# A change to a kernel

A Trainium2 kernel in Tile. Each change is traced through the code before it is run; then its result is given, and at the end why.

## The inputs

From the reference program:

~~~python
kernel_name = 'mk_sandwich_d1_jaxref_r8_b0f2b5'
~~~

The reference program's inputs, by name, type and shape:

~~~text
L0_attn_x: float32 [8, 256, 256]
L0_attn_Wq: float32 [256, 256]
L0_attn_Wk: float32 [256, 64]
L0_attn_Wv: float32 [256, 64]
L0_attn_Wo: float32 [256, 256]
L0_attn_b_out: float32 [256]
L0_ffn_w_router: float32 [8, 256]
L0_ffn_wg: float32 [8, 640, 256]
L0_ffn_wu: float32 [8, 640, 256]
L0_ffn_wd: float32 [8, 256, 640]
L0_ffn_sg: float32 [2, 640, 256]
L0_ffn_su: float32 [2, 640, 256]
L0_ffn_sd: float32 [2, 256, 640]
~~~

## The kernel

This version passes the check below. Parts that the changes do not touch are left out, as marked.

~~~python
from contextlib import ExitStack
import concourse.bass as bass
import concourse.tile as tile
from concourse import mybir
from concourse.bass import ts
from concourse.masks import make_identity
from concourse._compat import with_exitstack
F32 = mybir.dt.float32
F32R = mybir.dt.float32r
BF16 = mybir.dt.bfloat16
I32 = mybir.dt.int32
AF = mybir.ActivationFunctionType
ALU = mybir.AluOpType
AX = mybir.AxisListType
PSUM = bass.MemoryType.PSUM
P = 128
EPS = 1e-5
NEG = -1e30
HD = 8
HB = 32
SHIFT = 96
EB = 256
@with_exitstack
def attn_moe_kernel(
    ctx: ExitStack,
    tc: tile.TileContext,
    x: bass.AP,
    wq: bass.AP,
    wk: bass.AP,
    wv: bass.AP,
    wo: bass.AP,
    b_out: bass.AP,
    wr: bass.AP,
    shared: bass.AP,
    routed: bass.AP,
    rope: bass.AP,
    out: bass.AP,
):
    nc = tc.nc
    B, T, D = x.shape
    KC = D // P
    TT = T // P
    NT = B * TT
    NH = D // HD
    NSEL = routed.shape[0] // P
    WR = routed.shape[1]
    I = WR // 3 // KC
    IC = I // P
    WS = shared.shape[1]
    IS = WS // 3 // KC
    ISC = IS // P
    G = 4
    NKV = NH // G
    NK = NKV * HD
    NC = NKV // G
    J = 3
    NS = -(-NKV // J)
    KR = SHIFT + 2 * J
    QSCALE = HD**-0.5
    FT = 4
    NTOK = NT * P
    ET = EB // P
    RW = 4
    NBLK = (2 * NTOK - NSEL) // EB + NSEL
    const = ctx.enter_context(tc.tile_pool(name="const", bufs=1))
    keep = ctx.enter_context(tc.tile_pool(name="keep", bufs=1))
    dram = ctx.enter_context(
        tc.tile_pool(name="dram", bufs=1, space=bass.MemoryType.DRAM)
    )
    small = ctx.enter_context(tc.tile_pool(name="small", bufs=4))
    shared_pool = ctx.enter_context(tc.tile_pool(name="shared", bufs=1))
    ps_mm = ctx.enter_context(tc.tile_pool(name="ps_mm", bufs=5, space=PSUM))
    ps_tp = ctx.enter_context(tc.tile_pool(name="ps_tp", bufs=2, space=PSUM))
    ps_av = ctx.enter_context(tc.tile_pool(name="ps_av", bufs=1, space=PSUM))
    early = ExitStack()
    aconst = early.enter_context(tc.tile_pool(name="aconst", bufs=1))
    work = early.enter_context(tc.tile_pool(name="work", bufs=2))
    xs = keep.tile([P, NT, D], F32, name="xs")
    records = keep.tile([P, NT, 2, RW], I32, name="records")
    rows = dram.tile([NTOK, D], F32, name="rows")
    slots = dram.tile([NSEL * NTOK, RW], I32, name="slots")
    results = dram.tile([2 * NTOK + P, D], F32, name="results")
    shared_out = dram.tile([NTOK, D], F32, name="shared_out")
    ident = const.tile([P, P], F32, name="ident")
    make_identity(nc, ident)
    def load_x(b):
        nc.sync.dma_start(
            out=xs[:, ts(b, TT), :], in_=x[b].rearrange("(t p) d -> p t d", p=P)
        )
    load_x(0)
    wqkv = aconst.tile([P, KC, D + 2 * NK], F32, name="wqkv")
    for w, lo, n in ((wq, 0, D), (wk, D, NK), (wv, D + NK, NK)):
        nc.scalar.dma_start(
            out=wqkv[:, :, lo : lo + n], in_=w.rearrange("(k p) n -> p k n", p=P)
        )
    ropes = aconst.tile([P, 2, TT, HD], F32, name="ropes")
# ... lines 97 to 99 left out
    wo_sb = aconst.tile([P, KC, D], F32, name="wo_sb")
    nc.scalar.dma_start(out=wo_sb, in_=wo.rearrange("(k p) n -> p k n", p=P))
    bias = aconst.tile([P, D], F32, name="bias")
    nc.scalar.dma_start(out=bias, in_=b_out.partition_broadcast(P))
    wr_sb = const.tile([P, KC, NSEL], F32, name="wr_sb")
    nc.scalar.dma_start(out=wr_sb, in_=wr)
    mask = aconst.tile([P, P], BF16, name="mask")
    nc.gpsimd.memset(mask, 0.0)
    nc.gpsimd.affine_select(
        out=mask,
        in_=mask,
        pattern=[[-1, P]],
        compare_op=ALU.is_ge,
        fill=NEG,
        base=0,
        channel_multiplier=1,
    )
    ident_b = aconst.tile([P, P], BF16, name="ident_b")
    nc.vector.tensor_copy(ident_b, ident)
    ident_r = aconst.tile([P, P], F32R, name="ident_r")
    nc.vector.tensor_copy(ident_r, ident)
    order = const.tile([P, NSEL], F32, name="order")
    for e in range(NSEL):
        nc.gpsimd.memset(order[:, e : e + 1], float(NSEL - e))
    ones = const.tile([P, P], BF16, name="ones")
    before = const.tile([P, P], BF16, name="before")
    nc.gpsimd.memset(ones, 1.0)
    nc.gpsimd.affine_select(
        out=before,
        in_=ones,
        pattern=[[1, P]],
        compare_op=ALU.is_gt,
        fill=0.0,
        base=0,
        channel_multiplier=-1,
    )
    upto = const.tile([P, NSEL, NSEL], F32, name="upto")
    nc.gpsimd.memset(upto, 1.0)
    nc.gpsimd.affine_select(
        out=upto,
        in_=upto,
        pattern=[[1, NSEL], [-1, NSEL]],
        compare_op=ALU.is_ge,
        fill=0.0,
        base=0,
        channel_multiplier=0,
    )
    def counter(name, n, step, by_partition=0):
        i = const.tile([P, n], I32, name=f"{name}_i")
        nc.gpsimd.iota(i, pattern=[[step, n]], base=0, channel_multiplier=by_partition)
        f = const.tile([P, n], F32, name=name)
        nc.vector.tensor_copy(f, i)
        return f
    region0 = counter("region0", NSEL, NTOK)
    fills = counter("fills", NTOK // EB, EB)
    blocks = counter("blocks", NBLK, 1)
    cum = const.tile([P, NT + 1, NSEL], BF16, name="cum")
    nc.vector.memset(cum[:, 0, :], 0.0)
    place1 = aconst.tile([P, J, 1], F32, name="place1")
    nc.gpsimd.memset(place1[SHIFT:P], 1.0)
    for sign, base in ((1, 0), (-1, 1)):
        nc.gpsimd.affine_select(
            out=place1[SHIFT:P],
            in_=place1[SHIFT:P],
            pattern=[[-2 * sign, J], [0, 1]],
            compare_op=ALU.is_ge,
            fill=0.0,
            base=base,
            channel_multiplier=sign,
        )
    qAs, ksts, v_aug = [], [], []
    for i in range(3):
        t = aconst.tile([P, NS * G, T], F32R, name=f"qA_{i}")
        nc.vector.memset(t[:, (NS - 1) * G :, :].bitcast(F32), 0.0)
        qAs.append(t)
        t = aconst.tile([P, NKV, T], F32R, name=f"kst_{i}")
        nc.vector.memset(t[0:SHIFT].bitcast(F32), 0.0)
        for k0 in range(0, NKV, J):
            n = min(J, NKV - k0)
            nc.scalar.copy(
                t[SHIFT:P, k0 : k0 + n, :], place1[SHIFT:P, 0:n, :].to_broadcast([P - SHIFT, n, T])
            )
        ksts.append(t)
    for i in range(3 * TT):
        t = aconst.tile([P, NKV, 32], F32, name=f"v_aug{i}")
# ... lines 185 to 187 left out
    half = const.tile([P, FT], F32, name="half")
    nc.gpsimd.memset(half, -0.5)
    ws_sb = const.tile([P, WS], F32, name="ws_sb")
    per = NSEL * NTOK // P
    unused = aconst.tile([P, per, RW], I32, name="unused")
    nc.gpsimd.memset(unused, 0)
    nc.gpsimd.iota(
        unused[:, :, 1], pattern=[[0, per]], base=2 * NTOK, channel_multiplier=1
    )
    nc.gpsimd.memset(records, 0)
    nc.gpsimd.iota(
        records[:, :, :, 0], pattern=[[P, NT], [0, 2]], base=0, channel_multiplier=1
    )
    nc.gpsimd.iota(
        records[:, :, :, 1], pattern=[[2, NT], [1, 2]], base=0, channel_multiplier=2 * NT
    )
    def moments(mv, i, src):
        st = small.tile([P, 6], F32, tag="st", name="st")
        nc.vector.bn_stats(st, src)
        nc.vector.bn_aggr(mv[:, i, :], st)
    def rstd(mv, n):
        r = small.tile([P, n], F32, tag=f"rstd{n}", name="r")
        nc.gpsimd.tensor_scalar(r, mv[:, :, 1], EPS, None, ALU.add)
        nc.gpsimd.tensor_tensor(r, r, half[:, 0:n], ALU.pow)
        return r
    def normed(dst, src, mv, r, i):
        nc.vector.tensor_scalar(
            dst, src, mv[:, i, 0:1], r[:, i : i + 1], ALU.subtract, ALU.mult
        )
    timeline = []
    def at(when, step, *args):
        timeline.append((when, len(timeline), step, args))
    held = {}
    def clear_slots():
        nc.scalar.dma_start(out=slots.rearrange("(p r) c -> p r c", p=P), in_=unused)
    def load_shared():
        nc.scalar.dma_start(out=ws_sb, in_=shared)
    def norm1(b):
        mv = small.tile([P, TT, 2], F32, tag="mv1", name=f"mv1_{b}", bufs=2)
        for tt in range(TT):
            moments(mv, tt, xs[:, b * TT + tt, :])
        r = rstd(mv, TT)
        for tt in range(TT):
            xn = work.tile([P, D], F32, tag="xn", name=f"xn{b}_{tt}")
            normed(xn, xs[:, b * TT + tt, :], mv, r, tt)
            held["xn", b, tt] = xn
    def transposed(b, tt):
        xn = held.pop(("xn", b, tt))
        pt = ps_tp.tile([P, KC, P], F32, tag="tp", name=f"pxn{b}_{tt}")
        for k in range(KC):
            nc.tensor.transpose(pt[:, k, :], xn[:, ts(k, P)], ident)
        xnT = work.tile([P, KC, P], F32, tag="xnT", name=f"xnT{b}_{tt}", bufs=1)
        nc.scalar.copy(xnT, pt)
        held["xnT", b, tt] = xnT
    NHK = (D + NK) // HD
    H2 = HD // 2
    def project(b, tt):
        xnT = held.pop(("xnT", b, tt))
        pq = ps_tp.tile([P, D + 2 * NK], F32, tag="tp", name=f"pq{b}_{tt}")
        for k in range(KC):
# ... lines 248 to 259 left out
        ra = work.tile([P, NHK, HD], F32, tag="ra", name=f"ra{b}_{tt}", bufs=1)
        rb = work.tile([P, NHK, HD], F32, tag="rb", name=f"rb{b}_{tt}", bufs=1)
        cos, sin = ropes[:, 0, tt, :], ropes[:, 1, tt, :]
        nc.vector.tensor_tensor(
            ra, heads, cos.unsqueeze(1).to_broadcast([P, NHK, HD]), ALU.mult
        )
        for to, of in ((0, H2), (H2, 0)):
            nc.vector.tensor_tensor(
                rb[:, :, to : to + H2],
                heads[:, :, of : of + H2],
                sin[:, to : to + H2].unsqueeze(1).to_broadcast([P, NHK, H2]),
                ALU.mult,
            )
        full = work.tile([P, NHK, HD], F32, tag="full", name=f"full{b}_{tt}")
        nc.gpsimd.tensor_tensor(full, ra, rb, ALU.add)
        qs = work.tile([P, NS * G, J * HB], F32R, tag="qs", name=f"qs{b}_{tt}", bufs=1)
        ks = work.tile([P, NKV * HB], F32R, tag="ks", name=f"ks{b}_{tt}")
        held["qs", b, tt] = full, qs, ks
    def split(b, tt, i):
        full, qs, ks = held["qs", b, tt]
        if i == 0:
            to = ks.rearrange("p (h b a d) -> p h b a d", b=2, a=2, d=HD)
            of = full[:, NH:, :].unsqueeze(2).to_broadcast([P, NKV, 2, HD])
            pairs = [(to[:, :, :, 0, :], to[:, :, :, 1, :], of)]
        else:
            c, b2 = divmod(i - 1, 2)
            n = heads_in(c)
            to = qs[:, ts(c, G), 0 : n * HB].rearrange(
                "p g (j a b d) -> p j g a b d", a=2, b=2, d=HD
            )
            of = full[:, c * J * G : (c * J + n) * G, :].rearrange(
                "p (j g) d -> p j g d", g=G
            )
            pairs = [(to[:, :, :, 0, b2, :], to[:, :, :, 1, b2, :], of)]
        for low, high, of in pairs:
            nc.gpsimd.tensor_copy(high, of)
            nc.gpsimd.tensor_tensor(low, of, high, ALU.subtract)
    def heads_in(c):
        return min(J, NKV - c * J)
    def keysT(b, tt):
        ks = held["qs", b, tt][2]
        if tt == 0:
            held["kA", b] = work.tile(
# ... lines 303 to 305 left out
        pt = ps_tp.tile([P, NS, P], F32, tag="tp", name=f"pkT{b}_{tt}")
# ... lines 307 to 315 left out
        whole = NKV // J
# ... lines 317 to 319 left out
    def keys_apart(b):
        kA, kst = held.pop(("kA", b)), ksts[b % 3]
        for j in range(J):
            n = len(range(j, NKV, J))
            part = slice(HB * j, HB * j + HB)
            nc.sync.dma_start(
                out=kst[part, j:NKV:J, :].bitcast(F32), in_=kA[part, 0:n, :].bitcast(F32)
            )
    def queriesT(b, tt, c):
        qs = held["qs", b, tt][1]
        n = heads_in(c) * HB
        pt = ps_tp.tile([P, G, P], F32, tag="tp", name=f"pqT{b}_{tt}_{c}")
# ... lines 332 to 340 left out
    def maxima_of(b, tt):
        width = (tt + 1) * P
        for c in range(NS):
            per = min(512 // width, heads_in(c))
            for k0 in range(0, heads_in(c), per):
                nk = min(per, heads_in(c) - k0)
                ng = 512 // (nk * width)
                for g0 in range(0, G, ng):
                    yield c, c * J + k0, nk, g0, ng
    def maxima(b, tt, c, k0, nk, g0, ng):
        qA, kst = qAs[b % 3], ksts[b % 3]
        if ("nmx", b, tt) not in held:
            held["nmx", b, tt] = small.tile(
# ... lines 354 to 357 left out
        sc = ps_mm.tile([P, ng, nk, width], F32, tag="mm", name="sc")
# ... lines 359 to 380 left out
    def split_shift(b, tt):
        nmx = held.pop(("nmx", b, tt))
        nhl = small.tile([P, NKV, 2, G], F32R, tag="nhl", name=f"nhl{b}_{tt}", bufs=2)
        nc.vector.tensor_copy(nhl[:, :, 1, :], nmx)
        nc.vector.tensor_tensor(nhl[:, :, 0, :], nmx, nhl[:, :, 1, :], ALU.subtract)
        held["nhl", b, tt] = nhl
    def shiftT(b, tt):
        nhl = held.pop(("nhl", b, tt))
        pm = ps_tp.tile([2 * NH, P], F32, tag="tp", name=f"pm{b}_{tt}")
# ... lines 390 to 396 left out
        nm = work.tile([2 * NH, P], F32R, tag="nm", name=f"nm{b}_{tt}")
# ... lines 398 to 405 left out
    def weights_of(b, kv, s, t):
        sc = ps_mm.tile([P, G, P], F32, tag="mm", name="scT")
# ... lines 408 to 414 left out
        e = work.tile([P, G, P], F32, tag="ex", name="ex", bufs=EX)
        nc.scalar.activation(e, sc, AF.Exp, scale=QSCALE)
# ... lines 417 to 427 left out
    def values(b, c, s, t):
        if s == 0:
            held["av", b, c, t] = ps_av.tile([P, 512], F32, tag="av", name=f"av{b}_{c}_{t}")
# ... lines 431 to 440 left out
        if s == t:
            avs = work.tile([P, 512], F32, tag="avs", name="avs")
            nc.vector.tensor_copy(avs, held.pop(("av", b, c, t)))
            held["avs", b, c, t] = avs
    def softmaxed(b, c, t):
        avs = held.pop(("avs", b, c, t))
        if c == 0:
            held["cx", b, t] = work.tile([P, D], F32, tag="cx", name=f"cx{b}_{t}", bufs=4)
        cx = held["cx", b, t]
        pt = ps_tp.tile([P, G, G, 32], F32, tag="tp", name="pav")
# ... lines 451 to 454 left out
        rs = small.tile([P, G, G], F32, tag="rs", name="rs")
# ... lines 456 to 464 left out
    def contextT(b, t):
        cx = held.pop(("cx", b, t))
        pt = ps_tp.tile([P, KC, P], F32, tag="tp", name=f"pcx{b}_{t}")
        for k in range(KC):
            nc.tensor.transpose(pt[:, k, :], cx[:, ts(k, P)], ident)
        cxT = work.tile([P, KC, P], F32, tag="cxT", name=f"cxT{b}_{t}")
        nc.scalar.copy(cxT, pt)
        held["cxT", b, t] = cxT
    def projected(b, t):
        cxT = held.pop(("cxT", b, t))
        py = ps_tp.tile([P, D], F32, tag="tp", name=f"py{b}_{t}")
# ... lines 476 to 483 left out
        if t == 0:
            held["y", b] = (
                work.tile([P, TT, D], F32, tag="y", name=f"y{b}", bufs=1),
                small.tile([P, TT, 2], F32, tag="mvy", name=f"mvy{b}", bufs=2),
# ... lines 488 to 491 left out
    def norm_y(g):
        y, mvy = held["y", g]
        r = rstd(mvy, TT)
        for i in range(TT):
            normed(y[:, i, :], y[:, i, :], mvy, r, i)
    def residual(g, i):
        y, n = held["y", g][0], g * TT + i
        nc.gpsimd.tensor_tensor(xs[:, n, :], xs[:, n, :], y[:, i, :], ALU.add)
    def norm2(g):
        del held["y", g]
        mv2 = small.tile([P, TT, 2], F32, tag="mv2", name=f"mv2_{g}", bufs=2)
# ... lines 503 to 505 left out
        xn = shared_pool.tile([P, TT, D], F32, tag="x2n", name=f"x2n{g}")
# ... lines 507 to 512 left out
    def tokensT(g, i):
        if i == 0:
            held["x2T", g] = shared_pool.tile(
                [P, KC, T], F32, tag="x2T", name=f"x2T{g}", bufs=3
            )
        pt = ps_tp.tile([P, KC, P], F32, tag="tp", name=f"px2{g}_{i}")
        for k in range(KC):
            nc.tensor.transpose(pt[:, k, :], held["x2n", g][:, i, ts(k, P)], ident)
        nc.scalar.copy(held["x2T", g][:, :, ts(i, P)], pt)
    def sel(name, n=NSEL):
        return small.tile([P, TT, n] if n else [P, TT], F32, tag=name, name=name, bufs=2)
    def wide(a):
        return a.unsqueeze(2).to_broadcast([P, TT, NSEL])
    def logits(g):
        pl = ps_tp.tile([P, TT, NSEL], F32, tag="tp", name=f"pl{g}")
# ... lines 528 to 537 left out
        nc.scalar.activation(s, pl, AF.Exp, scale=-1.0)
        held["s", g] = s
    def best(s, k):
        m, eq, pr, hot = sel(f"m{k}", 0), sel("eq"), sel("pr", 0), sel(f"hot{k}")
        nc.vector.tensor_reduce(m, s, AX.X, ALU.max)
        nc.vector.tensor_tensor(eq, s, wide(m), ALU.is_equal)
        nc.vector.tensor_tensor(
            eq, eq, order.unsqueeze(1).to_broadcast([P, TT, NSEL]), ALU.mult
        )
        nc.vector.tensor_reduce(pr, eq, AX.X, ALU.max)
        nc.vector.tensor_tensor(hot, eq, wide(pr), ALU.is_equal)
        return m, hot
    def choose(g):
        s = held.pop(("s", g))
        nc.vector.tensor_scalar_add(s, s, 1.0)
        nc.vector.reciprocal(s, s)
        m1, hot1 = best(s, 1)
        nc.vector.scalar_tensor_tensor(s, hot1, -2.0, s, ALU.mult, ALU.add)
        m2, hot2 = best(s, 2)
        chosen = small.tile([P, TT, NSEL], BF16, tag="chosen", name="chosen", bufs=2)
        nc.vector.tensor_tensor(chosen, hot1, hot2, ALU.add)
        for i in range(TT):
            n = g * TT + i
            nc.vector.tensor_tensor(
                cum[:, n + 1, :], cum[:, n, :], chosen[:, i, :], ALU.add
            )
        held["hot", g] = hot1, hot2, chosen
        den = sel("den", 0)
        nc.vector.tensor_tensor(den, m1, m2, ALU.add)
        nc.vector.reciprocal(den, den)
        for k, m in enumerate((m1, m2)):
            weight = sel(f"weight{k}", 0)
            nc.vector.tensor_tensor(weight, m, den, ALU.mult)
            held["weight", g, k] = weight
    def places(g):
        hot1, hot2, chosen = held.pop(("hot", g))
        place = ps_tp.tile([P, TT, NSEL], F32, tag="tp", name=f"place{g}")
        for i in range(TT):
# ... lines 576 to 583 left out
        nc.vector.tensor_tensor(
            row, place, region0.unsqueeze(1).to_broadcast([P, TT, NSEL]), ALU.add
        )
        for k, hot in enumerate((hot1, hot2)):
            to_row = sel("to_row")
            nc.vector.tensor_tensor(to_row, hot, row, ALU.mult)
            to = small.tile([P, TT], I32, tag=f"to{k}", name=f"to{k}", bufs=2)
            row_of = sel("row_of", 0)
            nc.vector.tensor_reduce(row_of, to_row, AX.X, ALU.add)
            nc.vector.tensor_copy(to, row_of)
            held["to", g, k] = to
    def scatter(g, i):
        n = g * TT + i
        for k in range(2):
# ... lines 598 to 600 left out
            )
            put = nc.gpsimd.indirect_dma_start(
                out=slots,
                out_offset=bass.IndirectOffsetOnAxis(
                    ap=held["to", g, k][:, i : i + 1], axis=0
                ),
                in_=record,
                in_offset=None,
            )
            tc.declare_no_dep(put.ins, group="slots", reason="slots differ")
            tc.add_to_no_dep_group("slots", put.ins)
    def parts(w, ic):
        n = ic * P * KC
        gate, up = (
            w[:, lo : lo + n].rearrange("p (k i) -> p k i", k=KC) for lo in (0, n)
        )
        return gate, up, w[:, 2 * n :].rearrange("p (i d) -> p i d", d=D)
    def gate_up(w, ic, i, xT):
        gate, up, _ = parts(w, ic)
        gu = ps_mm.tile([P, 2, EB], F32, tag="mm", name="gu")
        for half, m in enumerate((gate, up)):
            for k in range(KC):
                nc.tensor.matmul(
                    gu[:, half, :],
                    lhsT=m[:, k, ts(i, P)],
                    rhs=xT[:, k, :],
                    start=(k == 0),
                    stop=(k == KC - 1),
                )
        return gu
    def down(w, ic, act, t):
        po = ps_mm.tile([P, D], F32, tag="mm", name="po")
        d = parts(w, ic)[2]
        for k in range(ic):
            nc.tensor.matmul(
                po,
                lhsT=act[:, k, ts(t, P)],
                rhs=d[:, k, :],
                start=(k == 0),
                stop=(k == ic - 1),
            )
        return po
    def shared_gate_up(b, i):
        if i == 0:
            held["act", b] = shared_pool.tile([P, ISC, T], F32, tag="sact", name=f"sact{b}")
        x2T = held["x2T", b]
        gu = gate_up(ws_sb, ISC, i, x2T)
        th = shared_pool.tile([P, T], F32, tag="th", name="th", bufs=2)
        nc.scalar.activation(th, gu[:, 0, :], AF.Tanh, scale=0.5)
        nc.vector.scalar_tensor_tensor(th, th, 1.0, gu[:, 0, :], ALU.add, ALU.mult)
        nc.vector.scalar_tensor_tensor(
            held["act", b][:, i, :], th, 0.5, gu[:, 1, :], ALU.mult, ALU.mult
        )
    def shared_down(b, t):
        po = down(ws_sb, ISC, held["act", b], t)
        if b == B - 1:
            nc.vector.tensor_copy(acc[:, b * TT + t, :], po)
            return
        ya = shared_pool.tile([P, D], F32, tag="ya", name=f"ya{b}_{t}", bufs=2)
        nc.vector.tensor_copy(ya, po)
        by_tile = shared_out.rearrange("(p n) d -> p n d", n=NT)
        nc.sync.dma_start(out=by_tile[:, b * TT + t, :], in_=ya)
    def shared_back():
        n = (B - 1) * TT
        nc.scalar.dma_start(
            out=acc[:, 0:n, :],
            in_=shared_out.rearrange("(p n) d -> p n d", n=NT)[:, 0:n, :],
        )
    def block_table():
        pc = ps_tp.tile([P, NSEL], F32, tag="tp", name="pc")
        nc.tensor.matmul(pc, lhsT=ones, rhs=cum[:, NT, :], start=True, stop=True)
        FB = NTOK // EB
        more = const.tile([P, NSEL, FB], F32, name="more")
        nc.vector.tensor_tensor(
            more,
            pc.unsqueeze(2).to_broadcast([P, NSEL, FB]),
            fills.unsqueeze(1).to_broadcast([P, NSEL, FB]),
            ALU.is_gt,
        )
        nb = const.tile([P, NSEL], F32, name="nb")
        nc.vector.tensor_reduce(nb, more, AX.X, ALU.add)
        nbs = nb.unsqueeze(1).to_broadcast([P, NSEL, NSEL])
        run = const.tile([P, NSEL, NSEL], F32, name="run")
        nc.vector.tensor_tensor(run, upto, nbs, ALU.mult)
        end = const.tile([P, NSEL], F32, name="end")
        nc.vector.tensor_reduce(end, run, AX.X, ALU.add)
        final = const.tile([P, 1], F32, name="final")
        nc.vector.tensor_scalar_add(final, end[:, NSEL - 1 : NSEL], -1.0)
        block = const.tile([P, NBLK], F32, name="block")
        nc.vector.tensor_scalar(block, blocks, final, None, ALU.min)
        shape = [P, NBLK, NSEL]
        def by_expert(a):
            return a.unsqueeze(1).to_broadcast(shape)
        def by_block(a):
            return a.unsqueeze(2).to_broadcast(shape)
        def summed(name, a):
            t = const.tile([P, NBLK], F32, name=name)
            nc.vector.tensor_reduce(t, a, AX.X, ALU.add)
            return t
        past = const.tile(shape, F32, name="past")
        nc.vector.tensor_tensor(past, by_expert(end), by_block(block), ALU.is_le)
        expert = summed("expert", past)
        which = const.tile([P, NBLK], I32, name="which")
        nc.vector.tensor_copy(which, expert)
        nc.vector.tensor_tensor(past, past, by_expert(nb), ALU.mult)
        start = summed("start", past)
        nc.vector.tensor_tensor(start, block, start, ALU.subtract)
        nc.vector.tensor_scalar_mul(start, start, float(EB))
        first = const.tile([P, NBLK], I32, name="first")
        nc.vector.scalar_tensor_tensor(
            first, expert, float(NTOK), start, ALU.mult, ALU.add
        )
        return which, first
    def gathered(dst, src, idx):
        nc.gpsimd.indirect_dma_start(
            out=dst,
            out_offset=None,
            in_=src,
            in_offset=bass.IndirectOffsetOnAxis(ap=idx, axis=0),
        )
    def number(engine, a, b, most):
        return engine.value_load(a[0:1, b : b + 1], min_val=0, max_val=most)
    def fetch_weights(b):
        held["w", b] = wpool.tile([P, 1, WR], F32, tag="w", name=f"w{b}")
        e = number(nc.sync, which, b, NSEL - 1)
        nc.sync.dma_start(
            out=held["w", b],
            in_=routed.rearrange("(e p) w -> p e w", p=P)[:, bass.ds(e, 1), :],
        )
    def fetch_records(b):
        held["of", b] = ffn.tile([P, ET, RW], I32, tag="of", name=f"of{b}", bufs=6)
        s = number(nc.gpsimd, first, b, NSEL * NTOK - EB)
        nc.gpsimd.dma_start(
            out=held["of", b],
            in_=slots[bass.ds(s, EB), :].rearrange("(p t) c -> p t c", t=ET),
        )
    def fetch_rows(b):
        held["xg", b] = [
            ffn.tile([P, D], F32, tag="xg", name=f"xg{b}_{t}", bufs=4 * ET)
            for t in range(ET)
        ]
        for t in range(ET):
            gathered(held["xg", b][t], rows, held["of", b][:, t, 0:1])
    def block_gate_up(w, xg, b):
        pt = ps_tp.tile([P, KC, EB], F32, tag="tp", name=f"pxg{b}")
        for t in range(ET):
            for k in range(KC):
                nc.tensor.transpose(pt[:, k, ts(t, P)], xg[t][:, ts(k, P)], ident)
        xgT = ffn.tile([P, KC, EB], F32, tag="xgT", name=f"xgT{b}")
        nc.scalar.copy(xgT, pt)
        act = ffn.tile([P, IC, EB], F32, tag="act", name=f"act{b}")
        for i in range(IC):
            gu = gate_up(w, IC, i, xgT)
            sg = ffn.tile([P, EB], F32, tag="sg", name="sg", bufs=3)
            nc.scalar.activation(sg, gu[:, 0, :], AF.Silu)
            nc.vector.tensor_tensor(act[:, i, :], sg, gu[:, 1, :], ALU.mult)
        return act
    def block_down(w, b, act):
        of = held.pop(("of", b))
        for t in range(ET):
            po = down(w, IC, act, t)
            y = ffn.tile([P, D], F32, tag="yb", name=f"yb{b}_{t}", bufs=4)
            nc.vector.tensor_scalar(y, po, of[:, t, 2:3].bitcast(F32), None, ALU.mult)
            nc.gpsimd.indirect_dma_start(
                out=results,
                out_offset=bass.IndirectOffsetOnAxis(ap=of[:, t, 1:2], axis=0),
                in_=y,
                in_offset=None,
            )
    def fetch_results(g):
        held["ye", g] = ffn.tile([P, FT, 2, D], F32, tag="ye", name=f"ye{g}", bufs=4)
        nc.sync.dma_start(
            out=held["ye", g],
            in_=results[0 : 2 * NTOK, :].rearrange("(p n k) d -> p n k d", n=NT, k=2)[
                :, ts(g, FT), :, :
            ],
        )
    def finish(g, tiles):
        some = slice(tiles[0], tiles[-1] + 1)
        y0, y1 = (held["ye", g][:, some, k, :] for k in range(2))
        lo, n = g * FT + tiles[0], len(tiles)
        a = acc[:, lo : lo + n, :]
        nc.gpsimd.tensor_tensor(y0, y0, y1, ALU.add)
        nc.vector.tensor_tensor(a, a, y0, ALU.add)
        mv3 = small.tile([P, n, 2], F32, tag="mv3", name=f"mv3_{g}", bufs=2)
        for j in range(n):
            moments(mv3, j, a[:, j, :])
        r = rstd(mv3, n)
        mr = small.tile([P, n], F32, tag="mr", name="mr", bufs=2)
        nc.vector.scalar_tensor_tensor(mr, mv3[:, :, 0], -1.0, r, ALU.mult, ALU.mult)
        for j in range(n):
            nc.scalar.activation(
                a[:, j, :], a[:, j, :], AF.Identity, scale=r[:, j : j + 1], bias=mr[:, j : j + 1]
            )
        nc.vector.tensor_tensor(a, a, xs[:, lo : lo + n, :], ALU.add)
        nc.sync.dma_start(
            out=out.rearrange("b (t p) d -> p (b t) d", p=P)[:, lo : lo + n, :], in_=a
        )
    EX = 9
    at(-0.9, clear_slots)
    at(-0.5, load_shared)
    for b in range(B):
# ... lines 803 to 822 left out
        for c in range(NC):
            for t in range(TT):
# ... lines 825 to 830 left out
                if c == NC - 1:
                    at(when + 0.15, contextT, b, t)
                    at(when + 0.19, projected, b, t)
        last = b == B - 1
        a = b + (1.175 if last else 1.22)
        at(a, norm_y, b)
        for t in range(TT):
            at(a + 0.02 + 0.01 * t, residual, b, t)
        at(a + 0.07, norm2, b)
        for t in range(TT):
            at(a + 0.12 + 0.02 * t, tokensT, b, t)
        at(a + 0.16, logits, b)
        at(a + 0.2, choose, b)
        at(a + 0.26, places, b)
        for t in range(TT):
            at(a + 0.28 + 0.03 * t, scatter, b, t)
    spans = {b: (b + 1.45, b + 2.45) for b in range(B - 4)}
    spans[B - 4] = B - 2.55, B - 1.4
    spans[B - 3] = B - 1.4, B - 0.1
    spans[B - 2] = B, B + 0.8
    for b, (a, z) in spans.items():
        step = (z - a) / (ISC + 2 * TT)
        for i in range(ISC):
            at(a + step * i, shared_gate_up, b, i)
        for t in range(TT):
            at(a + step * (ISC + 2 * t), shared_down, b, t)
    def free_early():
        nonlocal acc, wpool, ffn
        early.close()
        late = ctx.enter_context(tc.tile_pool(name="late", bufs=1))
        acc = late.tile([P, NT, D], F32, name="acc")
        wpool = ctx.enter_context(tc.tile_pool(name="wpool", bufs=3))
        ffn = ctx.enter_context(tc.tile_pool(name="ffn", bufs=2))
    def make_table():
        nonlocal which, first
        which, first = block_table()
    acc = wpool = ffn = which = first = None
    AHEAD = 2
    at(B + 0.26, free_early)
    at(B + 0.44, make_table)
    at(B + 0.5, fetch_weights, 0)
    at(B + 0.51, fetch_weights, 1)
    for b in range(AHEAD + 1):
        at(B + 0.56 + 0.01 * b, fetch_records, b)
    for b in range(AHEAD):
        at(B + 0.6 + 0.01 * b, fetch_rows, b)
    with tc.manual_schedule():
        for _, _, step, args in sorted(timeline, key=lambda e: e[:2]):
            step(*args)
    pending = None
    for b in range(NBLK):
        if b + AHEAD + 1 < NBLK:
            fetch_records(b + AHEAD + 1)
        if b + AHEAD < NBLK:
            fetch_weights(b + AHEAD)
            fetch_rows(b + AHEAD)
        w = held.pop(("w", b))[:, 0, :]
        act = block_gate_up(w, held["xg", b], b)
        if pending is not None:
            block_down(*pending)
        pending = (w, b, act)
        if b == NBLK // 2:
            shared_back()
    block_down(*pending)
    for i in range(ISC):
        shared_gate_up(B - 1, i)
    for t in range(TT):
        shared_down(B - 1, t)
    NF = NT // FT
    for g in range(NF - 1):
        fetch_results(g)
        finish(g, range(FT))
    fetch_results(NF - 1)
    finish(NF - 1, range(FT - TT))
    finish(NF - 1, range(FT - TT, FT))
def _rope_constants(np, T, dim, theta=10000.0):
    f = np.float32
    inv = (f(1.0) / np.power(f(theta), np.arange(0, dim, 2, dtype=f) / f(dim))).astype(f)
    freqs = np.outer(np.arange(T, dtype=f), inv).astype(f)
    cos, sin = np.cos(freqs), np.sin(freqs)
    both = np.stack([np.concatenate([cos, cos], 1), np.concatenate([-sin, sin], 1)])
    return np.ascontiguousarray(
        both.reshape(2, T // 128, 128, dim).transpose(2, 0, 1, 3).astype(f)
    )
def kernel(**inputs):
# ... lines 916 to 918 left out
    def given(name):
        return np.asarray(inputs["L0_" + name])
    def rows_inner(w):
        u, o, i = w.shape
        return np.ascontiguousarray(w.reshape(u, o, i // 128, 128).transpose(0, 3, 2, 1))
    x = given("attn_x")
    D = x.shape[2]
    arrays = {"x": x}
    for name in ("Wq", "Wk", "Wv", "Wo", "b_out"):
        arrays[name] = given("attn_" + name)
    arrays["w_router"] = rows_inner(given("ffn_w_router")[None])[0]
    def laid_out(w):
        return rows_inner(w).transpose(1, 0, 2, 3).reshape(128, w.shape[0], -1)
    sg, su, sd = (given("ffn_" + name) for name in ("sg", "su", "sd"))
    one = [w.reshape(1, -1, D) for w in (sg, su)] + [sd.transpose(1, 0, 2).reshape(1, D, -1)]
    arrays["shared"] = np.concatenate([laid_out(w)[:, 0] for w in one], 1)
    three = [laid_out(given("ffn_" + name)) for name in ("wg", "wu", "wd")]
    arrays["routed"] = np.concatenate(three, 2).transpose(1, 0, 2).reshape(-1, three[0].shape[2] * 3)
    arrays["rope"] = _rope_constants(np, x.shape[1], HD)
    nc = bacc.Bacc("TRN2", target_bir_lowering=False, num_devices=1)
    fed, args = {}, []
    for name, a in arrays.items():
        a = np.ascontiguousarray(a)
        fed[f"in_{name}"] = a
        args.append(
            nc.dram_tensor(
                f"in_{name}", a.shape, mybir.dt.from_np(a.dtype), kind="ExternalInput"
            ).ap()
        )
    args.append(nc.dram_tensor("out_0", x.shape, F32, kind="ExternalOutput").ap())
    with tile.TileContext(nc) as tc:
        attn_moe_kernel(tc, *args)
    return run(nc, [fed], core_ids=[0]).results[0]["out_0"]
~~~

## The check

Each version is built for the chip and then run in the instruction-level simulator with its race detector on. The run must end, and the outputs must be finite and agree with the reference within bounds. A version can fail by a data race, a semaphore race, a deadlock, NaN or inf, wrong values, a read of memory that it has not written, or a refusal by the build. The simulator fills memory that was never written with NaN and refuses most reads of bytes that still belong to an earlier tile. Tile gives a tile its slot at its first write; tiles of one tag take their slots in the order in which the code first writes them, while other ready work may be reordered; a deadlock over slots is found when the kernel is built.

## Change 1, to the kernel above

~~~diff
--- before.py
+++ after.py
@@ -78,8 +78,9 @@
     xs = keep.tile([P, NT, D], F32, name="xs")
     records = keep.tile([P, NT, 2, RW], I32, name="records")
     rows = dram.tile([NTOK, D], F32, name="rows")
-    slots = dram.tile([NSEL * NTOK, RW], I32, name="slots")
-    results = dram.tile([2 * NTOK + P, D], F32, name="results")
+    NSLOT = NSEL * NTOK + (NBLK - NSEL) * EB
+    slots = dram.tile([NSLOT, RW], I32, name="slots")
+    results = dram.tile([2 * NTOK + NSLOT, D], F32, name="results")
     shared_out = dram.tile([NTOK, D], F32, name="shared_out")
     ident = const.tile([P, P], F32, name="ident")
     make_identity(nc, ident)
@@ -152,7 +153,7 @@
         return f
     region0 = counter("region0", NSEL, NTOK)
     fills = counter("fills", NTOK // EB, EB)
-    blocks = counter("blocks", NBLK, 1)
+    blocks = counter("blocks", NBLK - NSEL, 1)
     cum = const.tile([P, NT + 1, NSEL], BF16, name="cum")
     nc.vector.memset(cum[:, 0, :], 0.0)
     place1 = aconst.tile([P, J, 1], F32, name="place1")
@@ -188,11 +189,11 @@
     half = const.tile([P, FT], F32, name="half")
     nc.gpsimd.memset(half, -0.5)
     ws_sb = const.tile([P, WS], F32, name="ws_sb")
-    per = NSEL * NTOK // P
+    per = NSLOT // P
     unused = aconst.tile([P, per, RW], I32, name="unused")
     nc.gpsimd.memset(unused, 0)
     nc.gpsimd.iota(
-        unused[:, :, 1], pattern=[[0, per]], base=2 * NTOK, channel_multiplier=1
+        unused[:, :, 1], pattern=[[1, per]], base=2 * NTOK, channel_multiplier=per
     )
     nc.gpsimd.memset(records, 0)
     nc.gpsimd.iota(
@@ -645,6 +646,11 @@
             held["act", b] = shared_pool.tile([P, ISC, T], F32, tag="sact", name=f"sact{b}")
         x2T = held["x2T", b]
         gu = gate_up(ws_sb, ISC, i, x2T)
+        if b == B - 1:
+            sg = shared_pool.tile([P, T], F32, tag="th", name="sg", bufs=2)
+            nc.scalar.activation(sg, gu[:, 0, :], AF.Silu)
+            nc.vector.tensor_tensor(held["act", b][:, i, :], sg, gu[:, 1, :], ALU.mult)
+            return
         th = shared_pool.tile([P, T], F32, tag="th", name="th", bufs=2)
         nc.scalar.activation(th, gu[:, 0, :], AF.Tanh, scale=0.5)
         nc.vector.scalar_tensor_tensor(th, th, 1.0, gu[:, 0, :], ALU.add, ALU.mult)
@@ -654,7 +660,9 @@
     def shared_down(b, t):
         po = down(ws_sb, ISC, held["act", b], t)
         if b == B - 1:
-            nc.vector.tensor_copy(acc[:, b * TT + t, :], po)
+            j = (b * TT + t) % FT
+            y = held["ye", b * TT // FT][:, j, 0, :]
+            nc.vector.tensor_tensor(acc[:, b * TT + t, :], po, y, ALU.add)
             return
         ya = shared_pool.tile([P, D], F32, tag="ya", name=f"ya{b}_{t}", bufs=2)
         nc.vector.tensor_copy(ya, po)
@@ -669,12 +677,12 @@
     def block_table():
         pc = ps_tp.tile([P, NSEL], F32, tag="tp", name="pc")
         nc.tensor.matmul(pc, lhsT=ones, rhs=cum[:, NT, :], start=True, stop=True)
-        FB = NTOK // EB
+        FB = NTOK // EB - 1
         more = const.tile([P, NSEL, FB], F32, name="more")
         nc.vector.tensor_tensor(
             more,
             pc.unsqueeze(2).to_broadcast([P, NSEL, FB]),
-            fills.unsqueeze(1).to_broadcast([P, NSEL, FB]),
+            fills[:, 1:].unsqueeze(1).to_broadcast([P, NSEL, FB]),
             ALU.is_gt,
         )
         nb = const.tile([P, NSEL], F32, name="nb")
@@ -686,30 +694,38 @@
         nc.vector.tensor_reduce(end, run, AX.X, ALU.add)
         final = const.tile([P, 1], F32, name="final")
         nc.vector.tensor_scalar_add(final, end[:, NSEL - 1 : NSEL], -1.0)
-        block = const.tile([P, NBLK], F32, name="block")
+        block = const.tile([P, NBLK - NSEL], F32, name="block")
         nc.vector.tensor_scalar(block, blocks, final, None, ALU.min)
-        shape = [P, NBLK, NSEL]
+        shape = [P, NBLK - NSEL, NSEL]
         def by_expert(a):
             return a.unsqueeze(1).to_broadcast(shape)
         def by_block(a):
             return a.unsqueeze(2).to_broadcast(shape)
         def summed(name, a):
-            t = const.tile([P, NBLK], F32, name=name)
+            t = const.tile([P, NBLK - NSEL], F32, name=name)
             nc.vector.tensor_reduce(t, a, AX.X, ALU.add)
             return t
         past = const.tile(shape, F32, name="past")
         nc.vector.tensor_tensor(past, by_expert(end), by_block(block), ALU.is_le)
         expert = summed("expert", past)
-        which = const.tile([P, NBLK], I32, name="which")
+        which = const.tile([P, NBLK - NSEL], I32, name="which")
         nc.vector.tensor_copy(which, expert)
         nc.vector.tensor_tensor(past, past, by_expert(nb), ALU.mult)
         start = summed("start", past)
         nc.vector.tensor_tensor(start, block, start, ALU.subtract)
-        nc.vector.tensor_scalar_mul(start, start, float(EB))
-        first = const.tile([P, NBLK], I32, name="first")
+        nc.vector.tensor_scalar(start, start, 1.0, float(EB), ALU.add, ALU.mult)
+        first = const.tile([P, NBLK - NSEL], I32, name="first")
         nc.vector.scalar_tensor_tensor(
-            first, expert, float(NTOK), start, ALU.mult, ALU.add
-        )
+            start, expert, float(NTOK), start, ALU.mult, ALU.add
+        )
+        empty = const.tile([P, NBLK - NSEL], F32, name="empty")
+        nc.vector.tensor_scalar(
+            empty, blocks, float(EB), float(NSEL * NTOK), ALU.mult, ALU.add
+        )
+        nc.vector.tensor_tensor(empty, empty, start, ALU.subtract)
+        nc.vector.tensor_scalar(block, blocks, final, None, ALU.is_gt)
+        nc.vector.tensor_tensor(empty, empty, block, ALU.mult)
+        nc.vector.tensor_tensor(first, start, empty, ALU.add)
         return which, first
     def gathered(dst, src, idx):
         nc.gpsimd.indirect_dma_start(
@@ -721,19 +737,25 @@
     def number(engine, a, b, most):
         return engine.value_load(a[0:1, b : b + 1], min_val=0, max_val=most)
     def fetch_weights(b):
-        held["w", b] = wpool.tile([P, 1, WR], F32, tag="w", name=f"w{b}")
-        e = number(nc.sync, which, b, NSEL - 1)
+        w = held["w", b] = wpool.tile([P, WR], F32, tag="w", name=f"w{b}")
+        if b < NSEL:
+            nc.sync.dma_start(out=w, in_=routed[ts(b, P), :])
+            return
+        e = number(nc.sync, which, b - NSEL, NSEL - 1)
         nc.sync.dma_start(
-            out=held["w", b],
+            out=w.unsqueeze(1),
             in_=routed.rearrange("(e p) w -> p e w", p=P)[:, bass.ds(e, 1), :],
         )
     def fetch_records(b):
         held["of", b] = ffn.tile([P, ET, RW], I32, tag="of", name=f"of{b}", bufs=6)
-        s = number(nc.gpsimd, first, b, NSEL * NTOK - EB)
-        nc.gpsimd.dma_start(
-            out=held["of", b],
-            in_=slots[bass.ds(s, EB), :].rearrange("(p t) c -> p t c", t=ET),
-        )
+        if b < NSEL:
+            engine = nc.sync if b < 2 else nc.gpsimd
+            of = slots[b * NTOK : b * NTOK + EB, :]
+        else:
+            engine = nc.gpsimd
+            s = number(engine, first, b - NSEL, NSLOT - EB)
+            of = slots[bass.ds(s, EB), :]
+        engine.dma_start(out=held["of", b], in_=of.rearrange("(p t) c -> p t c", t=ET))
     def fetch_rows(b):
         held["xg", b] = [
             ffn.tile([P, D], F32, tag="xg", name=f"xg{b}_{t}", bufs=4 * ET)
@@ -761,12 +783,14 @@
             po = down(w, IC, act, t)
             y = ffn.tile([P, D], F32, tag="yb", name=f"yb{b}_{t}", bufs=4)
             nc.vector.tensor_scalar(y, po, of[:, t, 2:3].bitcast(F32), None, ALU.mult)
-            nc.gpsimd.indirect_dma_start(
+            put = nc.gpsimd.indirect_dma_start(
                 out=results,
                 out_offset=bass.IndirectOffsetOnAxis(ap=of[:, t, 1:2], axis=0),
                 in_=y,
                 in_offset=None,
             )
+            tc.declare_no_dep(put.ins, group="results", reason="rows differ")
+            tc.add_to_no_dep_group("results", put.ins)
     def fetch_results(g):
         held["ye", g] = ffn.tile([P, FT, 2, D], F32, tag="ye", name=f"ye{g}", bufs=4)
         nc.sync.dma_start(
@@ -775,26 +799,41 @@
                 :, ts(g, FT), :, :
             ],
         )
-    def finish(g, tiles):
-        some = slice(tiles[0], tiles[-1] + 1)
-        y0, y1 = (held["ye", g][:, some, k, :] for k in range(2))
-        lo, n = g * FT + tiles[0], len(tiles)
-        a = acc[:, lo : lo + n, :]
-        nc.gpsimd.tensor_tensor(y0, y0, y1, ALU.add)
-        nc.vector.tensor_tensor(a, a, y0, ALU.add)
+    def halves(tiles):
+        return [tiles[i : i + 2] for i in range(0, len(tiles), 2)]
+    def of_both(g, tiles):
+        for some in halves(tiles):
+            y0, y1 = (held["ye", g][:, some[0] : some[-1] + 1, k, :] for k in range(2))
+            nc.gpsimd.tensor_tensor(y0, y0, y1, ALU.add)
+    def span(g, tiles):
+        return slice(g * FT + tiles[0], g * FT + tiles[-1] + 1)
+    def with_shared(g, tiles):
+        a = acc[:, span(g, tiles), :]
+        y = held["ye", g][:, tiles[0] : tiles[-1] + 1, 0, :]
+        nc.vector.tensor_tensor(a, a, y, ALU.add)
+    def third_norm(g, tiles):
+        n = len(tiles)
         mv3 = small.tile([P, n, 2], F32, tag="mv3", name=f"mv3_{g}", bufs=2)
-        for j in range(n):
-            moments(mv3, j, a[:, j, :])
+        for i, j in enumerate(tiles):
+            moments(mv3, i, acc[:, g * FT + j, :])
         r = rstd(mv3, n)
+        held["norm", g, tiles[0]] = mv3, r
+    def scaled(g, tiles):
+        mv3, r = held.pop(("norm", g, tiles[0]))
+        n = len(tiles)
         mr = small.tile([P, n], F32, tag="mr", name="mr", bufs=2)
-        nc.vector.scalar_tensor_tensor(mr, mv3[:, :, 0], -1.0, r, ALU.mult, ALU.mult)
-        for j in range(n):
+        nc.gpsimd.tensor_tensor(mr, mv3[:, :, 0], r, ALU.mult)
+        nc.gpsimd.tensor_scalar(mr, mr, -1.0, None, ALU.mult)
+        for i, j in enumerate(tiles):
+            a = acc[:, g * FT + j, :]
             nc.scalar.activation(
-                a[:, j, :], a[:, j, :], AF.Identity, scale=r[:, j : j + 1], bias=mr[:, j : j + 1]
-            )
-        nc.vector.tensor_tensor(a, a, xs[:, lo : lo + n, :], ALU.add)
+                a, a, AF.Identity, scale=r[:, i : i + 1], bias=mr[:, i : i + 1]
+            )
+    def with_residual(g, tiles):
+        n = span(g, tiles)
+        nc.vector.tensor_tensor(acc[:, n, :], acc[:, n, :], xs[:, n, :], ALU.add)
         nc.sync.dma_start(
-            out=out.rearrange("b (t p) d -> p (b t) d", p=P)[:, lo : lo + n, :], in_=a
+            out=out.rearrange("b (t p) d -> p (b t) d", p=P)[:, n, :], in_=acc[:, n, :]
         )
     EX = 9
     at(-0.9, clear_slots)
@@ -840,6 +879,12 @@
         for t in range(TT):
             at(a + 0.12 + 0.02 * t, tokensT, b, t)
         at(a + 0.16, logits, b)
+        if last:
+            at(a + 0.161, choose, b)
+            at(a + 0.22, places, b)
+            for t in range(TT):
+                at(a + 0.221, scatter, b, t)
+            continue
         at(a + 0.2, choose, b)
         at(a + 0.26, places, b)
         for t in range(TT):
@@ -859,7 +904,7 @@
         early.close()
         late = ctx.enter_context(tc.tile_pool(name="late", bufs=1))
         acc = late.tile([P, NT, D], F32, name="acc")
-        wpool = ctx.enter_context(tc.tile_pool(name="wpool", bufs=3))
+        wpool = ctx.enter_context(tc.tile_pool(name="wpool", bufs=3, reuse_waits="tile"))
         ffn = ctx.enter_context(tc.tile_pool(name="ffn", bufs=2))
     def make_table():
         nonlocal which, first
@@ -867,13 +912,13 @@
     acc = wpool = ffn = which = first = None
     AHEAD = 2
     at(B + 0.26, free_early)
-    at(B + 0.44, make_table)
-    at(B + 0.5, fetch_weights, 0)
-    at(B + 0.51, fetch_weights, 1)
-    for b in range(AHEAD + 1):
-        at(B + 0.56 + 0.01 * b, fetch_records, b)
-    for b in range(AHEAD):
-        at(B + 0.6 + 0.01 * b, fetch_rows, b)
+    at(B + 0.27, fetch_weights, 0)
+    at(B + 0.28, fetch_weights, 1)
+    for b in range(2):
+        at(B + 0.4, fetch_records, b)
+        at(B + 0.401, fetch_rows, b)
+    at(B + 0.41, make_table)
+    at(B + 0.45, fetch_records, 2)
     with tc.manual_schedule():
         for _, _, step, args in sorted(timeline, key=lambda e: e[:2]):
             step(*args)
@@ -884,7 +929,7 @@
         if b + AHEAD < NBLK:
             fetch_weights(b + AHEAD)
             fetch_rows(b + AHEAD)
-        w = held.pop(("w", b))[:, 0, :]
+        w = held.pop(("w", b))
         act = block_gate_up(w, held["xg", b], b)
         if pending is not None:
             block_down(*pending)
@@ -892,17 +937,33 @@
         if b == NBLK // 2:
             shared_back()
     block_down(*pending)
-    for i in range(ISC):
-        shared_gate_up(B - 1, i)
-    for t in range(TT):
-        shared_down(B - 1, t)
     NF = NT // FT
-    for g in range(NF - 1):
-        fetch_results(g)
-        finish(g, range(FT))
-    fetch_results(NF - 1)
-    finish(NF - 1, range(FT - TT))
-    finish(NF - 1, range(FT - TT, FT))
+    full, most, rest = (range(n, z) for n, z in ((0, FT), (0, FT - TT), (FT - TT, FT)))
+    behind = {
+        0: [(fetch_results, g) for g in range(NF)],
+        4: [(of_both, 0, full)],
+        5: [(with_shared, 0, full), (of_both, 1, full)],
+        6: [(third_norm, 0, full)],
+        7: [(scaled, 0, full), (with_shared, 1, full), (of_both, 2, full)],
+        8: [(third_norm, 1, full), (of_both, 3, full), (with_residual, 0, full)],
+        9: [(scaled, 1, full), (with_shared, 2, full)],
+        10: [(third_norm, 2, full), (with_residual, 1, full)],
+        11: [(scaled, 2, full), (with_shared, 3, most), (third_norm, 3, most)],
+    }
+    with tc.manual_schedule():
+        for i in range(ISC + TT):
+            if i < ISC:
+                shared_gate_up(B - 1, i)
+            else:
+                shared_down(B - 1, i - ISC)
+            for step, *args in behind.get(i, ()):
+                step(*args)
+        third_norm(NF - 1, rest)
+        scaled(NF - 1, most)
+        with_residual(2, full)
+        scaled(NF - 1, rest)
+        with_residual(NF - 1, most)
+        with_residual(NF - 1, rest)
 def _rope_constants(np, T, dim, theta=10000.0):
     f = np.float32
     inv = (f(1.0) / np.power(f(theta), np.arange(0, dim, 2, dtype=f) / f(dim))).astype(f)
~~~

### Trace

1. The hunks in order, without judgement.
   - `NSLOT` is added; `slots` and `results` (DRAM) grow.
   - `blocks` shrinks to NBLK - NSEL columns.
   - `unused` gets `per = NSLOT // P` and a new iota.
   - `shared_gate_up` takes a Silu branch for B-1 (tag th). `shared_down` for B-1 adds `ye` instead of copying.
   - `block_table` covers extra blocks only; `empty` is new.
   - `fetch_weights` and `fetch_records` become static for b < NSEL; two record loads move to sync.
   - `results` puts join a no-dep group.
   - `finish` splits into five steps (tags mv3, rstd, mr; `held["norm"]`).
   - Last-batch router times and the prefetch times move. `wpool` gets `reuse_waits="tile"`. The tail becomes a second manual schedule.

2. Sizes. One bank holds `pq` of 1.5·D floats, and `gu[:, half, :]` of EB = 256 takes a T-wide rhs, so D = 256, KC = 2 and T = 256, TT = 2 fit. The tail names groups 0 to 3, which fits NF = 4, NT = 16, B = 8, NTOK = 2048. For NSEL = 8, NBLK = 4088 // 256 + 8 = 23, so NBLK - NSEL = 15; NSEL = 16 also gives 15. `NSLOT` = NSEL·2048 + 3840, and 3840 / 128 = 30, so `per` is whole. NBLK is defined before `NSLOT` uses it.

3. Are 15 extra blocks enough? `fills[:, 1:]` is 256 ... 1792, FB = 7 columns, matching its broadcast. For c rows, `nb` is ceil(c/256) - 1 for c > 0 and 0 for c = 0. With n nonempty experts the sum is at most (4096 - n) / 256 < 16, so 15 suffice.

4. Table by hand. Take nb = [2, 0, 3, ...], end = [2, 2, 5, ...].
   - Block 0: no end <= 0, expert 0, start (0 - 0 + 1)·256 = 256.
   - Block 2: two ends pass, expert 2, start (2 - 2 + 1)·256 = 256, plus 2·2048.
   - The largest local start is 7·256 = 1792, ending exactly at 2048.
   - j > `final`: `empty` = NSEL·2048 + 256j - start, times 1, plus start, giving NSEL·2048 + 256j. For j = 14 that is `NSLOT - EB`, exactly the `value_load` maximum.
   - `final` = -1 (no extra blocks): expert 0, start 0, every block empty. This also stays in range.
   
   Values stay below 2^24, exact in the Vector engine's fp32. `block` is overwritten only after `past` and `start` read it, and Tile orders that reuse. The comparison operand `final` is a [P, 1] fp32 scalar in SBUF, a legal operand.

5. Do unused slots still lead somewhere safe? The clear writes slot p·per + r with destination 2·NTOK + per·p + r, below 2·NTOK + NSLOT, inside `results`. The token field and weight are 0 by memset, so the row gathered is row 0 and its contribution is 0. Slots in the empty tail are cleared by the same DMA, because `slots` has P·per rows.

6. Is the claim "rows differ" true between unordered `results` puts? The old base with `pattern=[[0, per]]` gave every r of one partition the same spare row, which would have made unordered writes overlap. Now each slot has its own spare row. Real rows come from `records`: p·2NT + 2n + k, one per token and choice. Blocks cover disjoint slots: 0..255 of each expert, extras from 256 on, and distinct empties; the repeated last block is gone. The Trainium skill's DMA page warns that DMAs on one queue are not ordered by completion and that indices in one scatter must be unique; both hold harmlessly here. `fetch_results` is outside the group and reads `results`, so its dependence on the puts stands, by the same declaration pair used for `slots`.

7. Early fetches. For b = 7, a = 8.175.
   - norm2 8.245, free_early 8.26, `fetch_weights` 0 and 1 at 8.27 and 8.28: `wpool` exists by then, and `routed` is an input.
   - logits 8.335, choose 8.336, places 8.395, scatter 8.396, records 8.4, rows 8.401, table 8.41, `fetch_records(2)` 8.45.
   
   The records follow the last scatter. `cum[:, 16, :]` is written by choose before the table's matmul. Blocks 0 to 2 are below NSEL, so `first` is not needed. The writer of `rows` is in left-out lines, presumably norm2; that is not settled here. `continue` skips only the ordinary choose, places and scatter calls.

8. Static layout. `routed[ts(b, P), :]` has rows b·128 + p, the same as expert e = b in "(e p) w". `w.unsqueeze(1)` is [P, 1, WR], matching the dynamic source. The popped `w` is already 2-D, as `parts` wants. Later indices b - NSEL run 0..14. In the loop at b = 0, records 3, weights 2 and rows 2 are fetched, and record 2 was already requested. The tag counts for of, xg and w are unchanged.

9. Tail by hand. Every `fetch_results` follows the last `block_down`; four `ye` tiles fit bufs=4. Group 0: both halves at 4, shared at 5, norm at 6, scale at 7, residual at 8. Group 1: 5, 7, 8, 9, 10. Group 2: 7, 9, 10, 11, then residual after the loop. Group 3: `of_both` at 8; tiles 0 and 1 shared and normed at 11. Entry 11 runs only if ISC + TT >= 12; ISC is not printed as a number, and at ISC = 10 the `shared_down` calls fall at i = 10 and 11.

10. Is `shared_down` reading a ready sum? (14 + t) % 4 = 2, 3 and 14 // 4 = 3, so it reads `held["ye", 3]` entries 2 and 3 after step 8 summed them. Its inputs are one PSUM tensor and one SBUF tensor, within the one-PSUM-input rule of the Trainium skill's PSUM page. `rest` gets no `with_shared`, so nothing is added twice. All 16 tiles get a residual and a store.

11. Could slots lock in manual order? mv3 has bufs=2: scaled(2) precedes third_norm(3, most) in entry 11; then most and rest coexist, two live. rstd2 has four slots and holds two. mr has two and each is consumed by its own activations. Every wait points to earlier program order. GpSimd's mr inputs are all in SBUF, and -(mean·r) equals the old value.

12. Silu and the old tanh form compute the same product; sg has th's shape and tag. `unused` grows by 30·16 = 480 bytes in aconst while tables in const shrink; no total can be formed. How the builder treats `reuse_waits="tile"` is not shown.

13. Weighing: no fault was found in the printed lines. The riskiest access is the unordered scatter into `results`, closed by `pattern=[[1, per]]` with `channel_multiplier=per` and the disjoint empty blocks. The remaining risk is the unseen ISC and the pool option. The forecast is a pass.

Verdict before the run: it passes the check (chance of passing: 84 in 100).

### Result

The version passed the check. It also gave the right result on a Trainium2 chip.

## Why change 1 passed

A near version failed with a data race:

~~~text
RaceCondition: Single-core race (core 0)
WRITE(results_88) without proper synchronization with prior op WRITE(results_88) that updates DMASW5_49 to 192, but this WRITE only waited on DMASW5_49 >= 176. Both are SDMA packets (numbered per (queue, engine) ring, over the whole run, in the order their producers registered them): prior is packets on SWDGE queue 0 (qPoolDynamic) engines 0,1,2,3,4,5,6,7 (#93 on engine 0); current is packets on SWDGE queue 0 (qPoolDynamic) engines 0,1,2,3,4,5,6,7 (#94 on engine 0): the two DMAs spray these bytes over their engines differently (or the simulator does not know which engine moves which byte of on [cut]
[cut]
~~~

From that version to this one:

~~~diff
--- before.py
+++ after.py
@@ -79,6 +79,7 @@
     records = keep.tile([P, NT, 2, RW], I32, name="records")
     rows = dram.tile([NTOK, D], F32, name="rows")
-    slots = dram.tile([NSEL * NTOK, RW], I32, name="slots")
-    results = dram.tile([2 * NTOK + P, D], F32, name="results")
+    NSLOT = NSEL * NTOK + (NBLK - NSEL) * EB
+    slots = dram.tile([NSLOT, RW], I32, name="slots")
+    results = dram.tile([2 * NTOK + NSLOT, D], F32, name="results")
     shared_out = dram.tile([NTOK, D], F32, name="shared_out")
     ident = const.tile([P, P], F32, name="ident")
@@ -189,9 +190,9 @@
     nc.gpsimd.memset(half, -0.5)
     ws_sb = const.tile([P, WS], F32, name="ws_sb")
-    per = NSEL * NTOK // P
+    per = NSLOT // P
     unused = aconst.tile([P, per, RW], I32, name="unused")
     nc.gpsimd.memset(unused, 0)
     nc.gpsimd.iota(
-        unused[:, :, 1], pattern=[[0, per]], base=2 * NTOK, channel_multiplier=1
+        unused[:, :, 1], pattern=[[1, per]], base=2 * NTOK, channel_multiplier=per
     )
     nc.gpsimd.memset(records, 0)
@@ -716,6 +717,14 @@
         first = const.tile([P, NBLK - NSEL], I32, name="first")
         nc.vector.scalar_tensor_tensor(
-            first, expert, float(NTOK), start, ALU.mult, ALU.add
-        )
+            start, expert, float(NTOK), start, ALU.mult, ALU.add
+        )
+        empty = const.tile([P, NBLK - NSEL], F32, name="empty")
+        nc.vector.tensor_scalar(
+            empty, blocks, float(EB), float(NSEL * NTOK), ALU.mult, ALU.add
+        )
+        nc.vector.tensor_tensor(empty, empty, start, ALU.subtract)
+        nc.vector.tensor_scalar(block, blocks, final, None, ALU.is_gt)
+        nc.vector.tensor_tensor(empty, empty, block, ALU.mult)
+        nc.vector.tensor_tensor(first, start, empty, ALU.add)
         return which, first
     def gathered(dst, src, idx):
@@ -745,5 +754,5 @@
         else:
             engine = nc.gpsimd
-            s = number(engine, first, b - NSEL, NSEL * NTOK - EB)
+            s = number(engine, first, b - NSEL, NSLOT - EB)
             of = slots[bass.ds(s, EB), :]
         engine.dma_start(out=held["of", b], in_=of.rearrange("(p t) c -> p t c", t=ET))
~~~

The place most likely to break is the set of writes to `results`. The code puts them in one group with `tc.declare_no_dep(put.ins, group="results", reason="rows differ")`, so no wait is added between two puts on account of `results`. The Trainium skill's DMA page states that two DMAs on one queue are not ordered without a completion wait, so the reason given must be true row by row.

Two things make it true. `pattern=[[1, per]]` with `channel_multiplier=per` and `base=2 * NTOK` gives each of the `NSLOT` slots its own spare row, and `results` now has `NSLOT` rows beyond the first `2 * NTOK`. Surplus blocks no longer repeat the last block: where `blocks` exceeds `final`, `first` becomes `NSEL * NTOK + EB * j`, a cleared region of its own, within the `NSLOT - EB` bound.

The near version had `pattern=[[0, per]]`, so the `per` slots of a partition shared one spare row, and it kept `first` at the clamped block. Its message reports a write to `results` that waited for `DMASW5_49 >= 176` while the prior write brings it to 192, one DMA short. The message names no rows. The lines that differ only give padding slots and surplus blocks rows of their own, so the fault was overlapping destination rows; whether the reported pair met on a shared spare row or in a repeated block is not shown. `fetch_results` reads only `results[0 : 2 * NTOK, :]`, so collisions on spare rows alone would not have reached the output.

The trace in hindsight. The forecast was right. Step 6 decided it: it tied "rows differ" to distinct spare rows and to "the repeated last block is gone", the two things the near version lacks. Steps 3 to 5 supply the bounds: at most 15 extra blocks, and a last start of NSEL·2048 + 3584 = `NSLOT - EB`.

Step 2 inferred the sizes from constants. Step 7 guessed that `norm2` writes `rows` in left-out lines. Steps 9 and 12 left `ISC` and `reuse_waits="tile"` open. Step 6 rested the ordering of `fetch_results` partly on the pair already used for `slots`. The result shows that none of these breaks this version, without showing the value of `ISC` or the option's exact meaning.

To carry over. When scatter DMAs are declared independent, check that every destination row is distinct, including the spare rows of padding slots and the rows of surplus blocks that a clamp would make repeat an earlier block.
